# Spacing the embedding-row gathers on the GpSimd queue with short filler writes to a scratch tile

A Trainium2 kernel in raw Bass, reviewed for correctness before it was run.

## The reference

~~~python
import numpy as np
import jax
import jax.numpy as jnp
def _softmax(x, axis=-1):
    return jax.nn.softmax(x, axis=axis)
def _gelu(x):
    return jax.nn.gelu(x, approximate=True)
def _silu(x):
    return jax.nn.silu(x)
def _sigmoid(x):
    return jax.nn.sigmoid(x)
def _layernorm(x, axis=-1, eps=1e-05):
    m = jnp.mean(x, axis=axis, keepdims=True)
    v = jnp.var(x, axis=axis, keepdims=True)
    return (x - m) / jnp.sqrt(v + eps)
def _scatter_add(tgt, idx, src, axis=0):
    return tgt.at[idx].add(src)
def _segment_sum(src, seg, n):
    return jax.ops.segment_sum(src, seg, n)
kernel_name = 'mk_dlrm_tower_d1_rec_r8_602d09'
def setup_inputs(seed: int=0):
    np.random.seed(seed)
    _w = jnp.asarray
    def _rec_inputs():
        import jax
        import jax.numpy as jnp
        _tk = jax.random.key(seed)
        dense_ctx = jax.random.normal(jax.random.fold_in(_tk, 190), (512, 16), jnp.float32)
        ids = jnp.stack([jax.random.randint(jax.random.fold_in(_tk, 200 + f), (512,), 0, v, jnp.int32) for f, v in enumerate([125000, 1000, 12500, 12500, 1250, 12500, 12500, 12500, 1250, 12500, 12500, 12500, 1000, 1000, 1250, 1000, 12500, 1000, 1250, 1000, 1000, 1000, 1000, 1000, 1000, 1000, 1000])], axis=1)
        tbl_0 = 0.05 * jax.random.normal(jax.random.fold_in(_tk, 500 + 0), (125000, 128), jnp.float32)
        tbl_1 = 0.05 * jax.random.normal(jax.random.fold_in(_tk, 500 + 1), (1000, 128), jnp.float32)
        tbl_2 = 0.05 * jax.random.normal(jax.random.fold_in(_tk, 500 + 2), (12500, 128), jnp.float32)
        tbl_3 = 0.05 * jax.random.normal(jax.random.fold_in(_tk, 500 + 3), (12500, 128), jnp.float32)
        tbl_4 = 0.05 * jax.random.normal(jax.random.fold_in(_tk, 500 + 4), (1250, 128), jnp.float32)
        tbl_5 = 0.05 * jax.random.normal(jax.random.fold_in(_tk, 500 + 5), (12500, 128), jnp.float32)
        tbl_6 = 0.05 * jax.random.normal(jax.random.fold_in(_tk, 500 + 6), (12500, 128), jnp.float32)
        tbl_7 = 0.05 * jax.random.normal(jax.random.fold_in(_tk, 500 + 7), (12500, 128), jnp.float32)
        tbl_8 = 0.05 * jax.random.normal(jax.random.fold_in(_tk, 500 + 8), (1250, 128), jnp.float32)
        tbl_9 = 0.05 * jax.random.normal(jax.random.fold_in(_tk, 500 + 9), (12500, 128), jnp.float32)
        tbl_10 = 0.05 * jax.random.normal(jax.random.fold_in(_tk, 500 + 10), (12500, 128), jnp.float32)
        tbl_11 = 0.05 * jax.random.normal(jax.random.fold_in(_tk, 500 + 11), (12500, 128), jnp.float32)
        tbl_12 = 0.05 * jax.random.normal(jax.random.fold_in(_tk, 500 + 12), (1000, 128), jnp.float32)
        tbl_13 = 0.05 * jax.random.normal(jax.random.fold_in(_tk, 500 + 13), (1000, 128), jnp.float32)
        tbl_14 = 0.05 * jax.random.normal(jax.random.fold_in(_tk, 500 + 14), (1250, 128), jnp.float32)
        tbl_15 = 0.05 * jax.random.normal(jax.random.fold_in(_tk, 500 + 15), (1000, 128), jnp.float32)
        tbl_16 = 0.05 * jax.random.normal(jax.random.fold_in(_tk, 500 + 16), (12500, 128), jnp.float32)
        tbl_17 = 0.05 * jax.random.normal(jax.random.fold_in(_tk, 500 + 17), (1000, 128), jnp.float32)
        tbl_18 = 0.05 * jax.random.normal(jax.random.fold_in(_tk, 500 + 18), (1250, 128), jnp.float32)
        tbl_19 = 0.05 * jax.random.normal(jax.random.fold_in(_tk, 500 + 19), (1000, 128), jnp.float32)
        tbl_20 = 0.05 * jax.random.normal(jax.random.fold_in(_tk, 500 + 20), (1000, 128), jnp.float32)
        tbl_21 = 0.05 * jax.random.normal(jax.random.fold_in(_tk, 500 + 21), (1000, 128), jnp.float32)
        tbl_22 = 0.05 * jax.random.normal(jax.random.fold_in(_tk, 500 + 22), (1000, 128), jnp.float32)
        tbl_23 = 0.05 * jax.random.normal(jax.random.fold_in(_tk, 500 + 23), (1000, 128), jnp.float32)
        tbl_24 = 0.05 * jax.random.normal(jax.random.fold_in(_tk, 500 + 24), (1000, 128), jnp.float32)
        tbl_25 = 0.05 * jax.random.normal(jax.random.fold_in(_tk, 500 + 25), (1000, 128), jnp.float32)
        tbl_26 = 0.05 * jax.random.normal(jax.random.fold_in(_tk, 500 + 26), (1000, 128), jnp.float32)
        _rk = jax.random.fold_in(_tk, 7)
        W_top1 = 0.0521996 * jax.random.normal(jax.random.fold_in(_tk, 801), (367, 512), jnp.float32)
        W_top2 = 0.0441942 * jax.random.normal(jax.random.fold_in(_tk, 802), (512, 256), jnp.float32)
        W_top3 = 0.0625 * jax.random.normal(jax.random.fold_in(_tk, 803), (256, 1), jnp.float32)
        b_top1 = jnp.zeros((512,), jnp.float32)
        b_top2 = jnp.zeros((256,), jnp.float32)
        return (dense_ctx, ids, tbl_0, tbl_1, tbl_2, tbl_3, tbl_4, tbl_5, tbl_6, tbl_7, tbl_8, tbl_9, tbl_10, tbl_11, tbl_12, tbl_13, tbl_14, tbl_15, tbl_16, tbl_17, tbl_18, tbl_19, tbl_20, tbl_21, tbl_22, tbl_23, tbl_24, tbl_25, tbl_26, W_top1, b_top1, W_top2, b_top2, W_top3)
    dense_ctx, ids, tbl_0, tbl_1, tbl_2, tbl_3, tbl_4, tbl_5, tbl_6, tbl_7, tbl_8, tbl_9, tbl_10, tbl_11, tbl_12, tbl_13, tbl_14, tbl_15, tbl_16, tbl_17, tbl_18, tbl_19, tbl_20, tbl_21, tbl_22, tbl_23, tbl_24, tbl_25, tbl_26, W_top1, b_top1, W_top2, b_top2, W_top3 = _rec_inputs()
    def _L0_rec_setup():
        import jax, jax.numpy as jnp
        import numpy as np
        def _tri_indices(num_feas):
            return np.array([i * num_feas + j for j in range(1, num_feas) for i in range(j)], dtype=np.int32)
        key = jax.random.key(seed)
        batch, num_feas, embed_dim = (2048, 27, 128)
        inputs = jax.random.normal(key, (batch, num_feas, embed_dim), dtype=jnp.float32)
        return {'inputs': inputs, 'num_feas': num_feas}
    _L0_rec_all = _L0_rec_setup()
    _L0_rec_in = {k: v for k, v in _L0_rec_all.items() if k in ()}
    del _L0_rec_all
    return {'dense_ctx': dense_ctx, 'ids': ids, 'tbl_0': tbl_0, 'tbl_1': tbl_1, 'tbl_2': tbl_2, 'tbl_3': tbl_3, 'tbl_4': tbl_4, 'tbl_5': tbl_5, 'tbl_6': tbl_6, 'tbl_7': tbl_7, 'tbl_8': tbl_8, 'tbl_9': tbl_9, 'tbl_10': tbl_10, 'tbl_11': tbl_11, 'tbl_12': tbl_12, 'tbl_13': tbl_13, 'tbl_14': tbl_14, 'tbl_15': tbl_15, 'tbl_16': tbl_16, 'tbl_17': tbl_17, 'tbl_18': tbl_18, 'tbl_19': tbl_19, 'tbl_20': tbl_20, 'tbl_21': tbl_21, 'tbl_22': tbl_22, 'tbl_23': tbl_23, 'tbl_24': tbl_24, 'tbl_25': tbl_25, 'tbl_26': tbl_26, 'W_top1': W_top1, 'b_top1': b_top1, 'W_top2': W_top2, 'b_top2': b_top2, 'W_top3': W_top3}
def reference(dense_ctx, ids, tbl_0, tbl_1, tbl_2, tbl_3, tbl_4, tbl_5, tbl_6, tbl_7, tbl_8, tbl_9, tbl_10, tbl_11, tbl_12, tbl_13, tbl_14, tbl_15, tbl_16, tbl_17, tbl_18, tbl_19, tbl_20, tbl_21, tbl_22, tbl_23, tbl_24, tbl_25, tbl_26, W_top1, b_top1, W_top2, b_top2, W_top3):
    import jax
    import jax.numpy as jnp
    def _L0_rec_ref(inputs, num_feas):
        import jax, jax.numpy as jnp
        import numpy as np
        def _tri_indices(num_feas):
            return np.array([i * num_feas + j for j in range(1, num_feas) for i in range(j)], dtype=np.int32)
        dot = jnp.einsum('bnd,bmd->bnm', inputs, inputs)
        idx = jnp.asarray(_tri_indices(num_feas))
        flat = dot.reshape(inputs.shape[0], num_feas * num_feas)
        return flat[:, idx]
    e = jnp.stack([tbl_0[ids[:, 0]], tbl_1[ids[:, 1]], tbl_2[ids[:, 2]], tbl_3[ids[:, 3]], tbl_4[ids[:, 4]], tbl_5[ids[:, 5]], tbl_6[ids[:, 6]], tbl_7[ids[:, 7]], tbl_8[ids[:, 8]], tbl_9[ids[:, 9]], tbl_10[ids[:, 10]], tbl_11[ids[:, 11]], tbl_12[ids[:, 12]], tbl_13[ids[:, 13]], tbl_14[ids[:, 14]], tbl_15[ids[:, 15]], tbl_16[ids[:, 16]], tbl_17[ids[:, 17]], tbl_18[ids[:, 18]], tbl_19[ids[:, 19]], tbl_20[ids[:, 20]], tbl_21[ids[:, 21]], tbl_22[ids[:, 22]], tbl_23[ids[:, 23]], tbl_24[ids[:, 24]], tbl_25[ids[:, 25]], tbl_26[ids[:, 26]]], axis=1)
    z = _L0_rec_ref(e, 27)
    z = z.reshape(z.shape[0], -1)
    h = jnp.concatenate([z, dense_ctx], axis=1)
    h = jnp.maximum(h @ W_top1 + b_top1, 0.0)
    h = jnp.maximum(h @ W_top2 + b_top2, 0.0)
    y = h @ W_top3
    return y
_drawn_inputs = setup_inputs
def setup_inputs(seed=0):
    import zlib
    import numpy as np
    out = dict(_drawn_inputs(seed))
    spreads = {'b_top1': (0.0, 0.1), 'b_top2': (0.0, 0.1)}
    factors = {}
    for name, (base, spread) in spreads.items():
        noise = np.random.default_rng([zlib.crc32(name.encode()), seed]).standard_normal(out[name].shape)
        drawn = base * np.exp(spread * noise) if base else spread * noise
        out[name] = jnp.asarray(drawn.astype(out[name].dtype))
    for name, factor in factors.items():
        out[name] = (out[name] * factor).astype(out[name].dtype)
    return out
~~~

## The kernel before

This version passed the check below.

~~~python
from contextlib import ExitStack
import numpy as np
import concourse.bass as bass
from concourse import mybir
P = 128
T = 4
B = T * P
F = 27
RING = F - 1
HALF = RING // 2
COLS = HALF + 1
DENSE = 16
H1, H2 = 512, 256
N1, N2 = H1 // P, H2 // P
KT = 4
LAST_K = 96
HOT = 10
CH = 8
PAIR = 2
ONEHOTS = 6
RAWS = 4
SPLITS = 4
PER = 6
GB = 8
SLOTS = 32
WARM = 4
V = [125000, 1000, 12500, 12500, 1250, 12500, 12500, 12500, 1250, 12500, 12500, 12500, 1000,
     1000, 1250, 1000, 12500, 1000, 1250, 1000, 1000, 1000, 1000, 1000, 1000, 1000, 1000]
ROWS = 1000
HOT_F = [f for f in range(F) if V[f] == ROWS][:HOT]
GAT_F = [f for f in range(F) if f not in HOT_F]
ORDER = GAT_F + HOT_F
NG = len(GAT_F)
GG = [list(range(a, min(a + PER, NG))) for a in range(0, NG, PER)]
PAIRS = [list(range(a, min(a + PAIR, HOT))) for a in range(0, HOT, PAIR)]
ES = 3
BY_ACT = [1 + b % 2 for b in range(len(PAIRS))]
BY_DVE = [CH - n for n in BY_ACT]
FIRST = [sum(BY_DVE[:b]) for b in range(len(PAIRS) + 1)]
GIVES = [[2, n - 1] for n in BY_DVE]
def gives_until(u):
    b = max(x for x in range(len(PAIRS)) if FIRST[x] <= u)
    return sum(map(len, GIVES[:b])) + sum(c < u - FIRST[b] for c in GIVES[b]) + 1
F32 = mybir.dt.float32
F32R = mybir.dt.float32r
I32 = mybir.dt.int32
I16 = mybir.dt.int16
U32 = mybir.dt.uint32
ALU = mybir.AluOpType
ACT = mybir.ActivationFunctionType
STEPS = """
    hot 0 0, hot 0 1, turn 0 0, hot 1 0, turn 0 1, hot 1 1, turn 0 2, hot 2 0, hot 2 1, turn 1 0, hot 3 0,
    turn 1 1, hot 3 1, hot 4 0, turn 1 2, hot 4 1, turn 2 0, dots 0 0, dots 0 1, turn 2 1, dots 1 0, dots 1 1,
    l1 0, turn 2 2, dots 2 0, l2 0, dots 2 1, l3 0, turn 3 0, l1 1, turn 3 1, turn 3 2, dots 3 0, l2 1, dots 3 1,
    l1 2, l3 1, l2 2, l1 3, l3 2, l2 3, l3 3"""
STEPS = [(x.split()[0], *map(int, x.split()[1:])) for x in STEPS.split(",")]
TURNS = [x[1:] for x in STEPS if x[0] == "turn"]
ACT_STEPS = """
    high 0, compare 0, high 1, copy 0, high 2, turn 0 0, compare 1, turn 0 1, copy 1, high 3, turn 0 2, compare 2,
    copy 2, high 4, turn 1 0, compare 3, turn 1 1, copy 3, compare 4, turn 1 2, copy 4"""
ACT_STEPS = [(x.split()[0], *map(int, x.split()[1:])) for x in ACT_STEPS.split(",")]
ACT_STEPS += STEPS[STEPS.index(("turn", 2, 0)):]
def build(nc, ids, ids_hot, hot_rows, tables, dense, w1, w2, wb, consts, take_c, out):
    with ExitStack() as ctx:
        def sb(name, shape, dt=F32):
            return ctx.enter_context(nc.sbuf_tensor(name, shape, dt))
        def sem(name):
            return ctx.enter_context(nc.semaphore(name))
        ids_sb = sb("ids_sb", [P, T * F], I32)
        csb = sb("csb", [P, P + 2 * CH])
        mask = sb("mask", [P, HALF], I32)
        idsb = sb("idsb", [P, len(PAIRS), PAIR, B], I16)
        raw = sb("raw", [P, RAWS, CH * P])
        hi = sb("hi", [P, SPLITS, CH * P], F32R)
        lo = sb("lo", [P, SPLITS, CH * P], F32R)
        onehot = sb("onehot", [P, ONEHOTS, PAIR * B], F32R)
        away = sb("away", [P, PAIR * B])
        onehot_a = sb("onehot_a", [P, 2, PAIR * B], F32R)
        E = sb("E", [P, ES, NG, P])
        eT = sb("eT", [P, B, SLOTS])
        G = sb("G", [P, KT, B])
        w1_sb = sb("w1_sb", [P, KT, H1])
        w2_sb = sb("w2_sb", [P, N1, H2])
        wb_sb = sb("wb_sb", [P, 2 * N2])
        h1 = raw[:, 0, :].rearrange("p (t n) -> p t n", t=2)
        h2 = raw[:, 1, 0:2 * H2].rearrange("p (t n) -> p t n", t=2)
        y = sb("y", [P, T])
        ident = csb[:, 0:P]
        ps = ctx.enter_context(nc.psum_tensor("ps", [P, 8, 512], F32))
        HOTS, NUMBERS, TURN, L1, L2, DOTS = (0, 4), 6, 2, 0, 1, (4, 6)
        ids_in, const_in, dense_in, w_in = sem("ids_in"), sem("const_in"), sem("dense_in"), sem("w_in")
        idsb_in = [sem(f"idsb_in{b}") for b in range(len(PAIRS))]
        raw_in = [sem(f"raw_in{k}") for k in range(HOT)]
        gathered = {(t, g): sem(f"gathered{t}_{g}") for t in range(T) for g in range(len(GG))}
        G_zero, pad_set = sem("G_zero"), sem("pad_set")
        hi_done, lo_done, numbers_out = sem("hi_done"), sem("lo_done"), sem("numbers_out")
        onehot_done, onehot_given = sem("onehot_done"), sem("onehot_given")
        away_done, onehot_a_done = sem("away_done"), sem("onehot_a_done")
        pair_done, hot_out, last_out = sem("pair_done"), sem("hot_out"), sem("last_out")
        turn_done, turn_out = sem("turn_done"), sem("turn_out")
        dots_done, base_out, dots_out = sem("dots_done"), sem("base_out"), sem("dots_out")
        l1_done, l1_out = sem("l1_done"), sem("l1_out")
        l2_done, l2_out = sem("l2_done"), sem("l2_out")
        l3_done, y_out, stored = sem("l3_done"), sem("y_out"), sem("stored")
        block = ctx.enter_context(nc.Block())
        def dots_bank(t, w):
            return DOTS[w]
        def spread(t, w, s, first, n):
            b0 = dots_bank(t, w)
            src = ps[32 * s:32 * s + F, b0:b0 + 2, 0:GB * 2 * F].rearrange("p b (g r j) -> p r j b g", r=2, j=F)
            return src[:, s % 2, first:first + 4 * (n - 1) + 1:4, :, :]
        def place(t, w, s, m, n):
            c0 = t * P + 32 * s + 2 * GB * w
            return G[32 * m:32 * m + F, 0:n, c0:c0 + 2 * GB].rearrange("p k (b g) -> p k b g", b=2)
        @block.sync
        def _(sp):
            sp.dma_start(ids_sb[:, :], ids).then_inc(ids_in, 16)
            for b in range(len(PAIRS)):
                k0, n = PAIRS[b][0], len(PAIRS[b])
                sp.dma_start(idsb[:, b, 0:n, :],
                             ids_hot[:, k0:k0 + n, :].to_broadcast([P, n, B])).then_inc(idsb_in[b], 16)
                for k in PAIRS[b]:
                    if k >= RAWS:
                        sp.wait_ge(lo_done, k - RAWS + 1)
                    sp.dma_start(raw[:, k % RAWS, :], hot_rows[:, k, :]).then_inc(raw_in[k], 16)
                if b == 2:
                    sp.wait_ge(G_zero, 1)
                    sp.dma_start(G[64:64 + DENSE + 1, KT - 1, :], dense).then_inc(dense_in, 16)
                    sp.dma_start(w1_sb[:, :, :], w1).then_inc(w_in, 16)
                    sp.dma_start(w2_sb[:, :, :], w2.rearrange("(k p) n -> p k n", p=P)).then_inc(w_in, 16)
                    sp.dma_start(wb_sb[:, :], wb).then_inc(w_in, 16)
                    sp.dma_start(mask[:, :], take_c).then_inc(w_in, 16)
            sp.wait_ge(y_out, 1)
            sp.dma_start(out.rearrange("(p t) f -> p (t f)", t=T), y[:, :]).then_inc(stored, 16)
            sp.wait_ge(stored, 16)
        @block.gpsimd
        def _(pool):
            pool.wait_ge(ids_in, 16)
            for t in range(T):
                if t >= ES:
                    pool.wait_ge(turn_out, TURNS.index((t - ES, len(GG) - 1)) + 1)
                for g, slots in enumerate(GG):
                    for slot in slots:
                        f = ORDER[slot]
                        pool.indirect_dma_start(
                            out=E[:, t % ES, slot, :], out_offset=None, in_=tables[f],
                            in_offset=bass.IndirectOffsetOnAxis(
                                ap=ids_sb[:, t * F + f:t * F + f + 1].bitcast(U32), axis=0),
                        ).then_inc(gathered[t, g], 16)
        @block.tensor
        def _(pe):
            def hot(b, half):
                if half == 0 and b >= 2:
                    pe.wait_ge(hot_out, PAIR * (b - 1))
                for c in range(half * CH // 2, (half + 1) * CH // 2):
                    u = FIRST[b] + c
                    if c < BY_DVE[b]:
                        pe.wait_ge(onehot_done, u + 1)
                    else:
                        pe.wait_ge(onehot_a_done, sum(BY_ACT[:b]) + c - BY_DVE[b] + 1)
                    for j, k in enumerate(PAIRS[b]):
                        if c == 0:
                            pe.wait_ge(lo_done, k + 1)
                        rows = slice(c * P, (c + 1) * P)
                        if c < BY_DVE[b]:
                            cols = onehot[:, u % ONEHOTS, j * B:(j + 1) * B]
                        else:
                            cols = onehot_a[:, c - BY_DVE[b], j * B:(j + 1) * B]
                        pe.matmul(ps[:, HOTS[b % 2] + j, :], hi[:, k % SPLITS, rows], cols, start=(c == 0), stop=False)
                        mm = pe.matmul(ps[:, HOTS[b % 2] + j, :], lo[:, k % SPLITS, rows], cols, start=False, stop=(c == CH - 1))
                    if c in GIVES[b]:
                        mm.then_inc(onehot_given, 1)
                    elif c == CH - 1:
                        mm.then_inc(pair_done, 1)
            def turn(t, g):
                i = TURNS.index((t, g))
                pe.wait_ge(gathered[t, g], 16 * len(GG[g]))
                if i:
                    pe.wait_ge(turn_out, i)
                for q, slot in enumerate(GG[g]):
                    mm = pe.transpose(ps[:, TURN + q // 4, q % 4 * P:(q % 4 + 1) * P], E[:, t % ES, slot, :], ident)
                mm.then_inc(turn_done, 1)
            def dots(t, w):
                if w == 0:
                    pe.wait_ge(turn_out, TURNS.index((t, len(GG) - 1)) + 1)
                    if t == 0:
                        pe.wait_ge(hot_out, HOT - 1)
                        pe.wait_ge(last_out, 1)
                        pe.wait_ge(pad_set, 1)
                v = 2 * t + w
                if v >= 2:
                    pe.wait_ge(dots_out, 4 * (v - 1))
                for g in range(2 * GB):
                    at = (g % GB) * 2 * F
                    for h in range(2):
                        c = t * P + 64 * h + 2 * (2 * GB * w + g)
                        mm = pe.matmul(ps[64 * h:64 * h + 64, dots_bank(t, w) + g // GB, at:at + 2 * F],
                                       eT[:, c:c + 2, :].rearrange("p s f -> p (s f)"), eT[:, c:c + 2, 0:F], start=True, stop=True)
                mm.then_inc(dots_done, 1)
            def layer1(t):
                if t == 0:
                    pe.wait_ge(w_in, 64)
                    pe.wait_ge(dense_in, 16)
                else:
                    pe.wait_ge(l1_out, t)
                pe.wait_ge(dots_out, 8 * (t + 1))
                for n in range(N1):
                    for k in range(KT):
                        rows = LAST_K if k == KT - 1 else P
                        mm = pe.matmul(ps[:, L1, n * P:(n + 1) * P], w1_sb[0:rows, k, n * P:(n + 1) * P],
                                       G[0:rows, k, t * P:(t + 1) * P], start=(n == 0 and k == 0),
                                       stop=(k == KT - 1), skip_group_check=True)
                mm.then_inc(l1_done, 1)
            def layer2(t):
                if t:
                    pe.wait_ge(l2_out, t)
                pe.wait_ge(l1_out, t + 1)
                for n in range(N2):
                    for k in range(N1):
                        mm = pe.matmul(ps[:, L2, n * P:(n + 1) * P], w2_sb[:, k, n * P:(n + 1) * P],
                                       h1[:, t % 2, k * P:(k + 1) * P], start=(n == 0 and k == 0),
                                       stop=(k == N1 - 1), skip_group_check=True)
                mm.then_inc(l2_done, 1)
            def layer3(t):
                pe.wait_ge(l2_out, t + 1)
                for k in range(N2):
                    mm = pe.matmul(ps[:, L2, H2 + t:H2 + t + 1], h2[:, t % 2, k * P:(k + 1) * P],
                                   wb_sb[:, N2 + k:N2 + k + 1], start=(k == 0), stop=(k == N2 - 1))
                mm.then_inc(l3_done, 1)
            pe.wait_ge(G_zero, 1)
            for _ in range(WARM):
                pe.matmul(ps[:, TURN, :], G[:, 0, 0:P], G[:, 0, :], start=True, stop=True)
            pe.wait_ge(const_in, 16)
            for kind, *x in STEPS:
                if kind == "hot":
                    hot(*x)
                elif kind == "turn":
                    turn(*x)
                elif kind == "dots":
                    dots(*x)
                elif kind == "l1":
                    layer1(*x)
                elif kind == "l2":
                    layer2(*x)
                else:
                    layer3(*x)
        @block.vector
        def _(dve):
            def low(k):
                dve.wait_ge(hi_done, k + 1)
                dve.tensor_tensor(lo[:, k % SPLITS, :], raw[:, k % RAWS, :],
                                  hi[:, k % SPLITS, :].bitcast(F32), ALU.subtract).then_inc(lo_done, 1)
            def columns(b, c):
                u, n = FIRST[b] + c, len(PAIRS[b])
                if c == 0:
                    dve.wait_ge(idsb_in[b], 16)
                if u >= ONEHOTS:
                    dve.wait_ge(onehot_given, gives_until(u - ONEHOTS))
                dve.tensor_tensor(onehot[:, u % ONEHOTS, 0:n * B],
                                  idsb[:, b, 0:n, :].rearrange("p k s -> p (k s)"),
                                  ps[:, NUMBERS, c:c + 1].to_broadcast([P, n * B]),
                                  ALU.is_equal).then_inc(onehot_done, 1)
            dve.memset(G[:, :, :], 0.0).then_inc(G_zero, 1)
            dve.memset(eT[:, :, F:], 0.0).then_inc(pad_set, 1)
            dve.wait_ge(numbers_out, 1)
            for b in range(len(PAIRS)):
                for c in range(BY_DVE[b]):
                    columns(b, c)
                    if b == 0 and c < len(PAIRS[0]):
                        low(PAIRS[0][c])
                    if b + 1 < len(PAIRS) and c in (3, 5) and (c - 3) // 2 < len(PAIRS[b + 1]):
                        low(PAIRS[b + 1][(c - 3) // 2])
            dve.wait_ge(pair_done, len(PAIRS))
            dve.tensor_copy(eT[:, :, NG + HOT - 1], ps[:, HOTS[(len(PAIRS) - 1) % 2] + 1, :]).then_inc(last_out, 1)
            dve.wait_ge(w_in, 64)
            for t in range(T):
                for w in range(2):
                    for s in range(4):
                        dve.wait_ge(base_out, 4 * (2 * t + w) + s + 1)
                        for m in range(4):
                            n = 4 if m == 0 else 3
                            op = dve.copy_predicated(
                                place(t, w, s, m, n),
                                mask[32 * m:32 * m + F, m:m + 4 * (n - 1) + 1:4].unsqueeze(2).unsqueeze(3)
                                .to_broadcast([F, n, 2, GB]), spread(t, w, s, m, n))
                        op.then_inc(dots_out, 1)
        @block.scalar
        def _(act):
            act.dma_start(csb[:, :], consts).then_inc(const_in, 16)
            def high(k):
                act.wait_ge(raw_in[k], 16)
                if k >= SPLITS:
                    act.wait_ge(pair_done, (k - SPLITS) // PAIR + 1)
                act.copy(hi[:, k % SPLITS, :], raw[:, k % RAWS, :]).then_inc(hi_done, 1)
            def columns(b):
                n = len(PAIRS[b])
                act.wait_ge(idsb_in[b], 16)
                for x in range(BY_ACT[b]):
                    c, before = BY_DVE[b] + x, sum(BY_ACT[:b]) + x
                    if before:
                        act.wait_ge(onehot_a_done, before)
                    act.activation(away[:, 0:n * B], idsb[:, b, 0:n, :].rearrange("p k s -> p (k s)"), ACT.Abs,
                                   bias=csb[:, P + CH + c:P + CH + c + 1]).then_inc(away_done, 1)
                    act.wait_ge(away_done, before + 1)
                    act.activation(onehot_a[:, x, 0:n * B], away[:, 0:n * B], ACT.Relu, bias=1.0,
                                   scale=-1.0).then_inc(onehot_a_done, 1)
            act.wait_ge(const_in, 16)
            act.copy(ps[:, NUMBERS, 0:CH], csb[:, P:P + CH]).then_inc(numbers_out, 1)
            for kind, a, b in ((*x, 0, 0)[:3] for x in ACT_STEPS):
                if kind == "copy":
                    act.wait_ge(pair_done, a + 1)
                    for j, k in enumerate(PAIRS[a]):
                        if k == HOT - 1:
                            continue
                        act.copy(eT[:, :, NG + k], ps[:, HOTS[a % 2] + j, :]).then_inc(hot_out, 1)
                elif kind == "high":
                    for k in PAIRS[a]:
                        high(k)
                elif kind == "compare":
                    columns(a)
                elif kind == "turn":
                    s0, ns = GG[b][0], len(GG[b])
                    i = TURNS.index((a, b))
                    act.wait_ge(turn_done, i + 1)
                    act.copy(eT[:, a * P:(a + 1) * P, s0:s0 + ns],
                             ps[:, TURN:TURN + 2, :].rearrange("p k (f b) -> p b (k f)", b=P)[:, :, 0:ns]
                             ).then_inc(turn_out, 1)
                elif kind == "dots":
                    act.wait_ge(dots_done, 2 * a + b + 1)
                    for s in range(4):
                        for m in range(4):
                            n = 4 if m < 2 else 3
                            op = act.copy(place(a, b, s, m, n), spread(a, b, s, HALF + m, n))
                        op.then_inc(base_out, 1)
                elif kind == "l1":
                    act.wait_ge(l1_done, a + 1)
                    act.activation(h1[:, a % 2, :], ps[:, L1, :], ACT.Relu).then_inc(l1_out, 1)
                elif kind == "l2":
                    act.wait_ge(l2_done, a + 1)
                    for n in range(N2):
                        op = act.activation(h2[:, a % 2, n * P:(n + 1) * P], ps[:, L2, n * P:(n + 1) * P],
                                            ACT.Relu, bias=wb_sb[:, n:n + 1])
                    op.then_inc(l2_out, 1)
            act.wait_ge(l3_done, T)
            act.copy(y[:, :], ps[:, L2, H2:H2 + T]).then_inc(y_out, 1)
def column_mask():
    mask = np.zeros((4, 32, HALF), np.int32)
    for k in range(HALF):
        mask[:, k + 1:k + HALF + 1, k] = 1
    return mask.reshape(P, HALF)
def first_layer_rows():
    rows = np.full((32, COLS), -1)
    for k in range(HALF):
        for i in range(RING):
            if i != k:
                j = k if k + 1 <= i <= k + HALF else k + HALF
                a, b = sorted((ORDER[i], ORDER[j]))
                rows[i, k] = b * (b - 1) // 2 + a
    for i in range(RING):
        a, b = sorted((ORDER[i], ORDER[RING]))
        rows[i, HALF] = b * (b - 1) // 2 + a
    assert sorted(rows[rows >= 0]) == list(range(F * (F - 1) // 2))
    return rows
def kernel(**inputs):
    import concourse.bacc as bacc
    from concourse.bass_utils import run_bass_kernel_spmd
    W1 = np.asarray(inputs["W_top1"])
    rows = first_layer_rows()
    w1 = np.zeros((4, 32, KT, H1), W1.dtype)
    for k in range(COLS):
        used = rows[:, k] >= 0
        w1[k % 4, used.nonzero()[0], k // 4] = W1[rows[used, k]]
    w1[2, 0:DENSE, KT - 1] = W1[F * (F - 1) // 2:]
    w1[2, DENSE, KT - 1] = np.asarray(inputs["b_top1"])
    ids = np.asarray(inputs["ids"]).reshape(2, 2, P // 4, T, F).transpose(0, 2, 1, 3, 4)
    numbers = CH * np.arange(P)[:, None] + np.arange(CH)
    consts = np.concatenate([np.eye(P), numbers, -numbers], 1).astype(np.float32)
    hot_rows = np.zeros((HOT, P, CH * P), np.float32)
    for k, f in enumerate(HOT_F):
        hot_rows[k, 0:ROWS // CH] = np.asarray(inputs[f"tbl_{f}"]).reshape(ROWS // CH, CH * P)
    dense = np.ones((DENSE + 1, B), np.float32)
    dense[0:DENSE] = np.asarray(inputs["dense_ctx"]).reshape(P, T, DENSE).transpose(2, 1, 0).reshape(DENSE, B)
    arrays = {
        "ids": ids.reshape(P, T * F),
        "ids_hot": ids.reshape(P, T, F)[:, :, HOT_F].transpose(2, 1, 0).reshape(1, HOT, B).astype(np.int16),
        "hot_rows": hot_rows.transpose(1, 0, 2),
        "dense": dense,
        "w1": w1.reshape(P, KT, H1),
        "w2": inputs["W_top2"],
        "wb": np.concatenate([np.asarray(inputs["b_top2"]).reshape(N2, P).T,
                              np.asarray(inputs["W_top3"]).reshape(N2, P).T], 1),
        "consts": consts,
        "mask": column_mask(),
    }
    for f in GAT_F:
        arrays[f"tbl_{f}"] = inputs[f"tbl_{f}"]
    nc = bacc.Bacc("TRN2", target_bir_lowering=False, num_devices=1)
    aps = {}
    for name in arrays:
        a = arrays[name] = np.ascontiguousarray(arrays[name])
        aps[name] = nc.dram_tensor(f"in_{name}", a.shape, mybir.dt.from_np(a.dtype), kind="ExternalInput").ap()
    out = nc.dram_tensor("out", (B, 1), F32, kind="ExternalOutput").ap()
    build(nc, aps["ids"], aps["ids_hot"], aps["hot_rows"], {f: aps[f"tbl_{f}"] for f in GAT_F}, aps["dense"],
          aps["w1"], aps["w2"], aps["wb"], aps["consts"], aps["mask"], out)
    r = run_bass_kernel_spmd(nc, [{f"in_{n}": a for n, a in arrays.items()}], core_ids=[0])
    return r.results[0]["out"]
~~~

## The change

The GpSimd queue issues 68 indirect row gathers, 17 for each of four batch tiles, almost back to back. The change breaks this stream up: after every third slot (`PAUSE = 3`) GpSimd clears a small bf16 scratch tile, `idle`. This delays the next descriptors a little and lets the sync-queue loads of hot rows and weights get their share of the DMA engines. No result depends on the scratch tile, so the arithmetic and every existing semaphore stay as they were.

~~~diff
--- before.py
+++ after.py
@@ -23,8 +23,9 @@
 PER = 6
 GB = 8
 SLOTS = 32
 WARM = 4
+PAUSE = 3
 V = [125000, 1000, 12500, 12500, 1250, 12500, 12500, 12500, 1250, 12500, 12500, 12500, 1000,
      1000, 1250, 1000, 12500, 1000, 1250, 1000, 1000, 1000, 1000, 1000, 1000, 1000, 1000]
 ROWS = 1000
 HOT_F = [f for f in range(F) if V[f] == ROWS][:HOT]
@@ -84,8 +85,9 @@
         wb_sb = sb("wb_sb", [P, 2 * N2])
         h1 = raw[:, 0, :].rearrange("p (t n) -> p t n", t=2)
         h2 = raw[:, 1, 0:2 * H2].rearrange("p (t n) -> p t n", t=2)
         y = sb("y", [P, T])
+        idle = sb("idle", [P, 512], mybir.dt.bfloat16)
         ident = csb[:, 0:P]
         ps = ctx.enter_context(nc.psum_tensor("ps", [P, 8, 512], F32))
         HOTS, NUMBERS, TURN, L1, L2, DOTS = (0, 4), 6, 2, 0, 1, (4, 6)
         ids_in, const_in, dense_in, w_in = sem("ids_in"), sem("const_in"), sem("dense_in"), sem("w_in")
@@ -146,8 +148,10 @@
                             out=E[:, t % ES, slot, :], out_offset=None, in_=tables[f],
                             in_offset=bass.IndirectOffsetOnAxis(
                                 ap=ids_sb[:, t * F + f:t * F + f + 1].bitcast(U32), axis=0),
                         ).then_inc(gathered[t, g], 16)
+                        if slot % PAUSE == PAUSE - 1:
+                            pool.memset(idle[:, :], 0.0)
         @block.tensor
         def _(pe):
             def hot(b, half):
                 if half == 0 and b >= 2:
~~~

## The check

The check is the build for the chip, then a run in the instruction-level simulator with its race detector on. The run must end, and the outputs must be finite and agree with the reference within bounds. The ways it can end:

A. it passes
B. a data race: two accesses to the same memory (SBUF, PSUM or DRAM) that nothing orders, a PSUM bank conflict among them
C. a semaphore race: a wait that different increments can meet, or an increment or clear that is not ordered with a wait and can change what the wait sees
D. deadlock or hang: instructions wait on each other for ever, whether the build finds the cycle, the simulator stops, or the run times out
E. NaN or inf turns up in an output or on the way
F. wrong values: finite, but they differ from the reference by more than the check allows
G. a read of memory that was never written or still holds another tile's data, or an access out of bounds
H. the build refuses the kernel: no space, an operand or instruction that the hardware rules do not allow, or a check of the builder such as low-precision accumulation
I. the chip stops the program with an error

## The review, before the run

The change touches one new SBUF tensor and one engine's stream. The rest matches the version that passed.

**Space.** Per-partition bytes before the change:
- `eT` 65536, `E` 26112, `onehot` 24576
- `raw`, `hi` and `lo` 16384 each
- `idsb` 10240; `onehot_a`, `G` and `w1_sb` 8192 each
- `away` and `w2_sb` 4096 each, and about 1.1 KB of small tensors

The total is about 209,480. `idle` adds 512 × 2 = 1024, giving about 210,500. The Trainium skill's SBUF page leaves about 208 KiB (212,992) on trn2, so it fits.

**Operand legality.** `pool.memset(idle[:, :], 0.0)` is an SBUF write on GpSimd with a bf16 zero and an aligned tile. There is no PSUM operand. Safe.

**Semaphore counts.** The memset carries no increment and no wait. Each gather still does `.then_inc(gathered[t, g], 16)`. The groups hold 6, 6 and 5 slots, and PE waits for `16 * len(GG[g])`, which is 96, 96 and 80. Unchanged.

**Deadlock.** A memset waits for nothing. GpSimd still blocks only on `ids_in` and, at t = 3, on `turn_out` for turn (0, 2). That turn needs only gathers issued earlier. Safe.

**Reuse of `E`.** The guard `pool.wait_ge(turn_out, ...)` still precedes the t = 3 gathers. Slower issue cannot break an order that is carried by semaphores.

**Values and NaN.** `idle` is never read and aliases nothing. `ids_sb`, `E` and `eT` are untouched.

**Ordering of the writes to `idle`.** The condition `slot % PAUSE == PAUSE - 1` holds for slots 2, 5, 8, 11 and 14. That is five memsets per tile and 20 over four tiles, all covering the same [128, 512] bytes. The first two are at t = 0, slots 2 and 5.

Between those two stand three `indirect_dma_start` calls. Each increments `gathered` when its DMA completes, and none of them reports that the memset has finished. GpSimd does not wait there either. The only later wait, `turn_out` at t = 3, descends from gather completions and not from a memset. So every pair of consecutive writes to `idle` rests on GpSimd program order alone.

Whether program order is enough is the open question. In hardware terms this particular pair looks harmless. Each Q7 core rewrites its own 16 partitions with the same zeros. However, the skill's GPSIMD page says completion gates only what waits on an instruction's semaphore, and consecutive Pool instructions are no barrier between cores.

The surrounding code suggests a strict detector. ScalarE waits on its own increments around `away`. `act.wait_ge(away_done, before + 1)` covers the read after write. `act.wait_ge(onehot_a_done, before)` covers only the overwrite of `away` after ScalarE's own earlier read. Nothing else needs that second wait.

ScalarE, VectorE and GpSimd contain no other repeated overlapping write without a semaphore path between. For example, `onehot` goes through `onehot_given`, and `lo` goes through `hi_done` and `pair_done`.

The counter-evidence is on TensorE. The four warm-up matmuls overwrite `ps[:, TURN, :]` with no wait and were accepted. TensorE completes matmuls in order and accumulates in place, so an exemption there need not extend to GpSimd. Last increments standing for several ops (`base_out`, `dots_out`) show that in-order completion is credited once a semaphore is observed. No semaphore is observed here.

**Least trust:** `pool.memset(idle[:, :], 0.0)`, a reused scratch destination with neither `then_inc` nor a wait before the next trip. A wait on the previous memset's own increment, or a distinct slice per pause, would remove the doubt.

Chances: A 0.37, B 0.57, C 0.01, D 0.01, E 0.005, F 0.01, G 0.005, H 0.015, I 0.005.

Forecast: B.

## The result

The version failed with a data race.

~~~text
RaceCondition: Single-core race (core 0)
WRITE(idle) without proper synchronization with prior op WRITE(idle) which is Pool instruction #8, but this WRITE is only synchronized with Pool instructions through #4.
Prior Instruction I-95 :  PL Memset out=[dt.bfloat16@idle_set:[[512, 128], [1, 512]]] mode=Const constant=0 
Current Instruction I-105 :  PL Memset out=[dt.bfloat16@idle_set:[[512, 128], [1, 512]]] mode=Const constant=0 
~~~

## The repair

A later version passed the same check. Against the failing version:

~~~diff
--- before.py
+++ after.py
@@ -94,6 +94,7 @@
         idsb_in = [sem(f"idsb_in{b}") for b in range(len(PAIRS))]
         raw_in = [sem(f"raw_in{k}") for k in range(HOT)]
         gathered = {(t, g): sem(f"gathered{t}_{g}") for t in range(T) for g in range(len(GG))}
+        paused = sem("paused")
         G_zero, pad_set = sem("G_zero"), sem("pad_set")
         hi_done, lo_done, numbers_out = sem("hi_done"), sem("lo_done"), sem("numbers_out")
         onehot_done, onehot_given = sem("onehot_done"), sem("onehot_given")
@@ -149,8 +150,11 @@
                             in_offset=bass.IndirectOffsetOnAxis(
                                 ap=ids_sb[:, t * F + f:t * F + f + 1].bitcast(U32), axis=0),
                         ).then_inc(gathered[t, g], 16)
-                        if slot % PAUSE == PAUSE - 1:
-                            pool.memset(idle[:, :], 0.0)
+                        if (t * NG + slot) % PAUSE == PAUSE - 1:
+                            n = (t * NG + slot) // PAUSE
+                            if n:
+                                pool.wait_ge(paused, n)
+                            pool.memset(idle[:, :], 0.0).then_inc(paused, 1)
         @block.tensor
         def _(pe):
             def hot(b, half):
~~~

## Which parts matter

Each of these was run through the same check:

- only the part of the repair at lines 97 to 97 (from `G_zero, pad_set = sem("G_zero"), sem("pad_set")`) of the failing version: failed with a data race, as before

## Why

**The fault.** The line is `pool.memset(idle[:, :], 0.0)`. Under `if slot % PAUSE == PAUSE - 1:` with `PAUSE = 3`, it runs at slots 2, 5, 8, 11 and 14 of each tile. That is five times per tile and 20 times over four tiles. Every run writes the same [128, 512] bf16 bytes of `idle`.

The memset increments nothing, and neither does any later compute instruction on GpSimd, so no engine, GpSimd included, can learn through a semaphore before the next memset that it has finished. What GpSimd does between two memsets does not help:

- The three `indirect_dma_start` calls (five across a tile boundary) increment `gathered[t, g]`, which counts landed gathers. PE waits on it, not GpSimd.
- The only wait GpSimd meets after `ids_in` is the one on `turn_out` at t = 3. Its count descends from gathers, transposes and ScalarE copies, and no memset of `idle` feeds it.

So two successive writes to `idle` rest on queue order alone. The detector does not accept that on this engine. Its message names exactly this pair, a `Memset` of `idle` as prior and as current instruction. It puts the prior write at Pool instruction #8 and says the current one is "only synchronized with Pool instructions through #4". Since 8 is past 4, the completion of the first write counts as unproven.

**The repair.** Two lines carry it. `pool.memset(idle[:, :], 0.0).then_inc(paused, 1)` makes each completion visible, and `pool.wait_ge(paused, n)` makes the next memset wait for it.

The counts are exact. `t * NG + slot` runs from 0 to 67, and the residues equal to 2 modulo 3 are 2, 5, ..., 65. That gives 22 memsets, numbered n = 0 to 21. Memset n waits for n increments, and exactly n memsets stand before it in the queue. The first needs no wait, hence `if n:`. No trip can wait for an increment that comes later in its own queue, so there is no deadlock. Only the memset increments `paused`.

The declaration `paused = sem("paused")` is needed for the name, but run alone it failed with the same data race. The memset lines without the declaration have no `paused` to use; that was not run.

The new condition `(t * NG + slot) % PAUSE` is not itself the ordering. It counts across tiles, so that `n` numbers the memsets without gaps, and it moves some pauses and raises their number from 20 to 22. Keeping the old condition with a separate running counter should serve equally well; not run.

The repair gives the order the detector asks for, rather than hiding the accesses from it. Since `idle` is never read and always gets zeros, that order changes no result.

**Not settled.** The message does not show how Pool instructions are numbered or which event accounts for #4. Nor does it state which trip it caught; the earliest possible pair is slots 2 and 5 of tile 0. No run shows whether the fillers help timing, or what the added waits cost.

## On a chip

Probably only the checker objects. By the code both memsets write the same zeros and nothing reads `idle`, so no order of the two can change a result. The Trainium skill's GPSIMD engine page adds that each core serves its own 16 partitions and moves on when its share is done, so this pair does not even cross cores; no chip run is shown.

## The review in hindsight

The forecast was right in letter and place. The deciding step was to ask what could report a memset's completion. It found that the gathers' increments do not, that `turn_out` "descends from gather completions and not from a memset", and so that the pair "rests on GpSimd program order alone". Reading ScalarE's self-waits around `away` as a sign of a strict detector, and refusing to carry the TensorE warm-up matmuls over to GpSimd, kept that finding from being argued away.

The review also rightly separated harm from acceptance: it called the pair harmless in hardware terms and still forecast a race. The first of the two cures it suggested, a wait on the previous memset's own increment, is the one that passed; the distinct slices were not run. No real flaw stands out. Leaving 0.37 on a pass reflected that no earlier accepted line tested two unsynchronised overlapping GpSimd writes.

## What to carry to other kernels

When filler or pacing instructions are added to a hand-synchronised kernel, check their destination like any other buffer: on GpSimd this check asked for a semaphore path from the first write to a second write of the same bytes, even on the same queue and even though nobody reads the data. Increments on neighbouring DMAs report those DMAs, not the compute instruction beside them. Adding a semaphore is not enough by itself; let the earlier instruction, or a compute instruction or an explicit drain after it on the same engine, increment it and let the later one wait, with a count that matches the number of earlier trips.
